# A change to a kernel

A Trainium2 kernel in Tile for eight cores. Each change is traced through the code before it is run; then its result is given, and at the end why.

## The inputs

From the reference program:

~~~python
kernel_name = 'mk_seq_postln_d1_jaxref_r4_67778f'
~~~

The reference program's inputs, by name, type and shape, before any split over the cores:

~~~text
L0_attn_x: bfloat16 [8, 512, 256]
L0_attn_Wqkv: bfloat16 [256, 768]
L0_attn_Wo: bfloat16 [256, 256]
L0_attn_bo: bfloat16 [256]
L0_ffn_ln1_w: bfloat16 [256]
L0_ffn_ln1_b: bfloat16 [256]
L0_ffn_w_qkv: bfloat16 [256, 768]
L0_ffn_w_proj: bfloat16 [256, 256]
L0_ffn_ln2_w: bfloat16 [256]
L0_ffn_ln2_b: bfloat16 [256]
L0_ffn_gate_w: bfloat16 [256, 8]
L0_ffn_gate_b: bfloat16 [8]
L0_ffn_w1: bfloat16 [8, 256, 1024]
L0_ffn_w2: bfloat16 [8, 1024, 256]
~~~

## The kernel

This version passes the check below. Parts that the changes do not touch are left out, as marked.

~~~python
import math
import numpy as np
import concourse.bass as bass
from concourse import mybir
from concourse.libnrt import PhysicalAddress, get_dma_mask_from_physical, logical_to_physical_core_id
A = mybir.ActivationFunctionType
ALU = mybir.AluOpType
AX = mybir.AxisListType
BF = mybir.dt.bfloat16
FP = mybir.dt.float16
F32 = mybir.dt.float32
I32 = mybir.dt.int32
T, D, H, HD, E, HID = 512, 256, 16, 16, 8, 1024
NT = T // 128
CORES = ("core_a", "core_b", "hbm")
def input_shard_spec():
    return {"L0_attn_x": (CORES, None, None)}
def _tables():
    half = HD // 2
    inv = 1.0 / 10000.0 ** (np.arange(half, dtype=np.float32) / np.float32(half))
    tok = np.arange(T, dtype=np.float32).reshape(128, NT).T.reshape(-1)
    ang = tok[None, :] * inv[:, None]
    c, s = np.cos(ang), np.sin(ang)
    ct = np.concatenate([c, c], 0)
    st = np.concatenate([-s, s], 0)
    return np.concatenate([np.tile(ct, (8, 1)), np.tile(st, (8, 1))], 1).astype(np.float32)
def kernel(tc, ins, outs):
# ... lines 28 to 33 left out
    rev = np.tile(E - np.arange(E, dtype=np.float32), (128, 1))
# ... lines 35 to 38 left out
    iota_d = nc.inline_tensor(np.concatenate([np.tile(0.0 + np.arange(T), (128, 1)), eye], 1).astype(np.float16), name="iota_d")
    EPS = 1e-5
    with tc.sbuf_pool(name="w", bufs=1) as wp:
        mats = wp.tile([128, 3, 128], BF, name="mats")
        nc.sync.dma_start(out=mats[:, 0:2], in_=mats_d[:, 0:256].rearrange("p (a b) -> p a b", a=2))
        x = wp.tile([128, NT, D], BF, name="x")
        xv = ins["L0_attn_x"][0].rearrange("(p t) d -> p t d", t=NT)
        nc.scalar.dma_start(out=x[:, 0:2], in_=xv[:, 0:2])
        wqkv = wp.tile([128, 2, 3 * D], BF, name="wqkv")
# ... lines 48 to 50 left out
        rope = wp.tile([128, 2, T], BF, name="rope")
        nc.scalar.dma_start(out=x[:, 2:4], in_=xv[:, 2:4])
        nc.sync.dma_start(out=rope[:], in_=rope_d[:].rearrange("p (a b) -> p a b", a=2))
        eyef = wp.tile([128, 142], F32, name="eyef")
# ... lines 55 to 58 left out
        iotah = wp.tile([128, T + 128], FP, name="iotah")
        nc.sync.dma_start(out=iotah[:], in_=iota_d[:])
        iota, eyeh = iotah[:, 0:T], iotah[:, T:T + 128]
        wo = wp.tile([128, 2, D], BF, name="wo")
        nc.sync.dma_start(out=wo[:], in_=ins["L0_attn_Wo"][:, :].rearrange("(k p) n -> p k n", p=128))
        bo = wp.tile([128, D], BF, name="bo")
        nc.sync.dma_start(out=bo[:], in_=ins["L0_attn_bo"][:].rearrange("(o n) -> o n", o=1).to_broadcast([128, D]))
        lnrow = wp.tile([8, 128], BF, name="lnrow")
        for i, n in enumerate(("ln1_w", "ln1_b", "ln2_w", "ln2_b")):
            nc.sync.dma_start(out=lnrow[2 * i:2 * i + 2, :], in_=ins["L0_ffn_" + n][:].rearrange("(k p) -> k p", p=128))
        wqkv2 = wp.tile([128, 2, 3 * D], BF, name="wqkv2")
        nc.sync.dma_start(out=wqkv2[:], in_=ins["L0_ffn_w_qkv"][:, :].rearrange("(k p) n -> p k n", p=128))
        wpj = wp.tile([128, 2, D], BF, name="wpj")
        nc.sync.dma_start(out=wpj[:], in_=ins["L0_ffn_w_proj"][:, :].rearrange("(k p) n -> p k n", p=128))
        gw = wp.tile([128, 2, E], BF, name="gw")
        nc.sync.dma_start(out=gw[:], in_=ins["L0_ffn_gate_w"][:, :].rearrange("(k p) n -> p k n", p=128))
        gb = wp.tile([1, E], BF, name="gb")
        nc.sync.dma_start(out=gb[:], in_=ins["L0_ffn_gate_b"][:].rearrange("(o n) -> o n", o=1))
        w1 = wp.tile([128, E, 2, HID], BF, name="w1")
        w2 = wp.tile([128, E, 8, D], BF, name="w2")
        for e in range(E):
            nc.sync.dma_start(out=w1[:, e], in_=ins["L0_ffn_w1"][e].rearrange("(k p) h -> p k h", p=128))
            nc.sync.dma_start(out=w2[:, e], in_=ins["L0_ffn_w2"][e].rearrange("(k p) h -> p k h", p=128))
        pid = nc.sync.partition_id()
        nc.scalar.preload_act_table_set("natural_log_exp_and_others")
        eps = wp.tile([128, 2], F32, name="eps")
        nc.vector.memset(eps[:, 0:1], 1e-6)
        nc.vector.memset(eps[:, 1:2], EPS)
        mhalf = wp.tile([128, 4], F32, name="mhalf")
        nc.gpsimd.memset(mhalf[:], -0.5)
        onesr = wp.tile([1, 128], BF, name="onesr")
        nc.vector.memset(onesr[:], 1.0)
        onesb = wp.tile([128, 128], BF, name="onesb")
        nc.gpsimd.memset(onesb[:], 1.0)
        onesh = wp.tile([128, 128], FP, name="onesh")
        nc.gpsimd.memset(onesh[:], 1.0)
        onesm = wp.tile([128, 128], FP, name="onesm")
        nc.gpsimd.memset(onesm[:], 1.0 / D)
        one8 = wp.tile([128, E], F32, name="one8")
        nc.gpsimd.memset(one8[:], 1.0)
        cz = wp.tile([128, E + 1], F32, name="cz")
        nc.gpsimd.memset(cz[:], 0.0)
        vaug1, vaug2 = [], []
        for h in range(2):
            v_ = wp.tile([128, 2, H, 17], BF, name=f"vaug1_{h}")
            nc.gpsimd.memset(v_[:, :, :, 16:17], 1.0)
            vaug1.append(v_)
        for h in range(2):
            v_ = wp.tile([128, 2, H, 17], FP, name=f"vaug2_{h}")
            nc.gpsimd.memset(v_[:, :, :, 16:17], 1.0)
            vaug2.append(v_)
        wsw = wp.tile([128, 2, 2, 16, 2, 8], BF, name="wsw")
        wv4 = wqkv[:, :, 0:512].rearrange("p k (s h c i) -> p k s h c i", s=2, c=2, i=8)
        def swap(m, eng):
            hs = slice(8 * m, 8 * m + 8)
            for k in range(2):
                for c in range(2):
                    eng.tensor_copy(wsw[:, k, :, hs, c, :], wv4[:, k, :, hs, 1 - c, :])
        xb = wp.tile([128, NT, D], FP, name="xb")
        swap(0, nc.vector)
        swap(1, nc.gpsimd)
        nc.gpsimd.tensor_tensor(xb[:], x[:], bo[:].unsqueeze(1).to_broadcast([128, NT, D]), ALU.add)
        wsw2 = wsw[:].rearrange("p k s h c i -> p k (s h c i)")
        def forward(safe):
            a_cm, r_cm = tc.sbuf_pool(name="a", bufs=1), tc.sbuf_pool(name="r", bufs=3)
            ap = a_cm.__enter__()
            rp = r_cm.__enter__()
            rsum = ap.tile([128, 2, NT, H], F32, name="rsum")
            QUADS = [(m, par) for m in range(2) for par in range(2)]
            at_cm = tc.sbuf_pool(name="at", bufs=1)
            atp = at_cm.__enter__()
            x1 = atp.tile([128, NT, D], F32, name="x1")
            x2 = ap.tile([128, NT, D], F32, name="x2")
            x3 = ap.tile([128, NT, D], F32, name="x3")
            z2h = [ap.tile([128, 2, D], FP, name=f"z2h{h}") for h in range(2)]
            lnc = ap.tile([128, 8], F32, name="lnc")
            hT = [atp.tile([128, 2, 256], FP, name=f"hT{h}") for h in range(2)]
            xT = [atp.tile([128, 2, 256], BF, name=f"xT{h}") for h in range(2)]
            O1 = [atp.tile([128, 2, D], BF, name=f"O1_{h}") for h in range(2)]
            O2 = [atp.tile([128, 2, D], FP, name=f"O2_{h}") for h in range(2)]
            KQ = [[atp.tile([128, 2, 256], BF, name=f"k1_{m}{h}") for h in range(2)] for m in range(2)]
            KT = [[KQ[m][h][:, 0] for h in range(2)] for m in range(2)]
            QT = [[[atp.tile([128, 256], BF, name=f"q1_{m}{c}{h}") for h in range(2)] for c in range(2)] for m in range(2)]
            KT2 = [[atp.tile([128, 256], FP, name=f"k2_{m}{h}") for h in range(2)] for m in range(2)]
            QT2 = [[[atp.tile([128, 256], FP, name=f"q2_{m}{c}{h}") for h in range(2)] for c in range(2)] for m in range(2)]
            x1g = ap.tile([128, NT, E], F32, name="x1g")
            good = ap.tile([128, 5], F32, name="good")
            ghl = ap.tile([128, 2, 2, E], FP, name="ghl")
            cbt = ap.tile([128, E], F32, name="cbt")
            wg = ap.tile([128, 2, 2, E], FP, name="wg")
            ohb = ap.tile([128, NT, E], BF, name="ohb")
            ohl = ap.tile([128, NT, E], BF, name="ohl")
            yts = [ap.tile([128, 2, T], BF, name=f"yt{i}") for i in range(3)]
            ps_cm = tc.psum_pool(name="ps", bufs=3)
            psp = ps_cm.__enter__()
            pm_cm = tc.psum_pool(name="pm", bufs=1)
            pmp = pm_cm.__enter__()
            def misc(shape, dt=F32):
                return pmp.tile(shape, dt, tag="m", name="m", bufs=1)
            def one(tag, shape, dt=F32):
                return (psp if tag == "s" else pmp).tile(shape, dt, tag=tag, name=tag, **({} if tag == "s" else {"bufs": 1}))
            def scores(KT, QT, ai, m, par, qh, kp):
                ss = [psp.tile([128, 2, 2, 256], F32, tag="s", name="s") for _ in range(2)]
                for kk in range(2):
                    for g in range(4):
                        r = slice(32 * g, 32 * g + 32)
                        nc.tensor.matmul(ss[g // 2][:, g % 2, kk, :], KT[m][kp][r, kk * 128:(kk + 1) * 128], QT[m][par][qh][r, :], start=True, stop=True)
                out = []
                for u in range(2):
                    P = atp.tile([128, 2, 2, 256], BF, tag="P", name="P", bufs=18)
                    nc.scalar.activation(P[:], ss[u][:], A.Exp, scale=0.25)
                    out.append(P)
                return out
            def values(Ps, V, O, ai, m, par, qh):
                last = ai == 1 and qh == 1 and m == 1 and par == 1
                av = one("av", [128, 2, 4, 17])
                rec = rp.tile([128, 2, 4], F32, tag="rec", name="rec")
                Ov = O[qh][:].rearrange("p t (m g c i) -> p t m g c i", m=2, c=2, i=16)
                for tt in range(2):
                    for g in range(4):
                        h = m * 8 + 2 * g + par
                        for kt in range(NT):
                            nc.tensor.matmul(av[:, tt, g, :], Ps[kt // 2][g // 2][:, g % 2, kt % 2, tt * 128:(tt + 1) * 128], V[kt // 2][:, kt % 2, h, :], start=(kt == 0), stop=(kt == NT - 1))
                    if last:
                        nc.vector.reciprocal(rec[:, tt], av[:, tt, :, 16])
                        nc.vector.tensor_tensor(Ov[:, tt, m, :, par, :], av[:, tt, :, 0:16], rec[:, tt, :].unsqueeze(2).to_broadcast([128, 4, 16]), ALU.mult)
                    if tt == 0:
                        yield
                if not last:
                    nc.vector.reciprocal(rec[:], av[:, :, :, 16])
                for tt in range(0 if last else 2):
                    nc.vector.tensor_tensor(Ov[:, tt, m, :, par, :], av[:, tt, :, 0:16], rec[:, tt, :].unsqueeze(2).to_broadcast([128, 4, 16]), ALU.mult)
                den = rsum[:, ai].rearrange("p t (m c g) -> p t m c g", m=2, c=2)[:, 2 * qh:2 * qh + 2, m, par, :]
                nc.vector.tensor_copy(den, av[:, :, :, 16])
                yield
            def rsqrt(outp, inp):
                nc.gpsimd.tensor_tensor(outp, inp, mhalf[:, 0:inp.shape[1]], ALU.pow)
            def stats(mv, src):
                st = rp.tile([128, 6], F32, tag="st", name="st")
                nc.vector.bn_stats(st[:], src)
                nc.vector.bn_aggr(mv, st[:])
            def norm(out, src, mv, r):
                nc.vector.tensor_scalar(out, src, mv, r, ALU.subtract, ALU.mult)
            def xtr(h, tag):
                m_ = one(tag, [128, 2, 2, 128], BF)
                for k in range(2):
                    for t in range(2):
                        nc.tensor.transpose(m_[:, k, t, :], x[:, 2 * h + t, k * 128:(k + 1) * 128], identb)
                nc.vector.tensor_copy(xT[h][:].rearrange("p a b -> p (a b)"), m_[:].rearrange("p k a b -> p (k a b)"))
            def prep(m, h, ta, tb):
# ... lines 209 to 216 left out
                sq = rp.tile([128, 2, 256], BF, tag="sq", name="sq")
                if m == 0:
                    nc.scalar.activation(sq[:], pA[:], A.Square)
                tt = rp.tile([128, 2, 2, 256], BF, tag="tt", name="tt")
                nc.vector.tensor_tensor(tt[:, 1], pB[:], rc[1], ALU.mult)
                nc.vector.tensor_tensor(tt[:, 0], pA[:], rc[0], ALU.mult)
                q = rp.tile([128, 2, 256], BF, tag="q", name="q")
# ... lines 224 to 228 left out
                l = rp.tile([128, 2, 256], F32, tag="l", name="l")
                nc.scalar.activation(l[:], ms[:], A.Ln, bias=eps[:, 0:1])
                rr = rp.tile([128, 2, 256], BF, tag="rr", name="rr")
                nc.scalar.activation(rr[:], l[:], A.Exp, scale=-0.5)
                kq = KQ[m][h]
                nc.vector.tensor_tensor(kq[:], q[:], rr[:], ALU.mult)
                for par in range(2):
                    nc.vector.tensor_scalar(QT[m][par][h][:], kq[:, 1], eyef[:, 128 + par:129 + par], None, ALU.mult)
                yield
            def vproj(h):
                mv_ = one(("m", "av")[h], [128, 2, D])
                for t in range(2):
                    for k in range(2):
                        nc.tensor.matmul(mv_[:, t, :], xT[h][:, k, t * 128:(t + 1) * 128], wqkv[:, k, 512:768], start=(k == 0), stop=(k == 1))
                nc.vector.tensor_copy(vaug1[h][:, :, :, 0:16], mv_[:].rearrange("p t (h i) -> p t h i", h=H))
            def gate_prep():
                m_ = misc([128, 8], BF)
                nc.tensor.transpose(m_[:], lnrow[:], mats[0:8, 0, 0:8])
                nc.vector.tensor_copy(lnc[:], m_[:])
                mt = misc([128, 2, 2, 128], BF)
                for k in range(2):
                    for c in range(2):
                        nc.tensor.transpose(mt[:, c, k, :], wpj[:, k, c * 128:(c + 1) * 128], identb)
                wt = rp.tile([128, 2, 2, 128], BF, tag="wt", name="wt", bufs=1)
                nc.vector.tensor_copy(wt[:], mt[:])
                gp = rp.tile([128, 2, 2, E], F32, tag="gp", name="gp", bufs=1)
                for k in range(2):
                    nc.vector.tensor_scalar(gp[:, 0, k, :], gw[:, k, :], lnc[:, 4 + k:5 + k], None, ALU.mult)
                    nc.vector.tensor_scalar(gp[:, 1, k, :], gw[:, k, :], lnc[:, 6 + k:7 + k], None, ALU.mult)
                gh = rp.tile([128, 2, 2, 2, E], FP, tag="gh", name="gh", bufs=1)
                nc.vector.tensor_copy(gh[:, 0], gp[:])
                nc.vector.tensor_tensor(gh[:, 1], gp[:], gh[:, 0], ALU.subtract)
                yield
                mg = misc([128, 2, E])
                for c in range(2):
                    for i in range(4):
                        nc.tensor.matmul(mg[:, c, :], (onesm, onesh)[c][:], gh[:, i // 2, c, i % 2, :], start=(i == 0), stop=(i == 3 and c == 0))
                nc.tensor.matmul(mg[:, 1, :], onesr[:], gb[:], start=False, stop=True)
                nc.vector.tensor_copy(cbt[:], mg[:, 1, :])
                gpp = rp.tile([128, 2, E], F32, tag="gpp", name="gpp", bufs=1)
# ... lines 269 to 271 left out
                nc.vector.tensor_tensor(ghl[:, 1], gpp[:], ghl[:, 0], ALU.subtract)
                yield
                mw = misc([128, 2, E])
                for k in range(2):
# ... lines 276 to 278 left out
                nc.vector.tensor_tensor(wg[:, 1], mw[:], wg[:, 0], ALU.subtract)
                yield
            def vproj2(qh, tag):
                mv_ = one(tag, [128, 2, D])
                for tt in range(2):
                    for k in range(2):
                        nc.tensor.matmul(mv_[:, tt, :], hT[qh][:, k, tt * 128:(tt + 1) * 128], wqkv2[:, k, 512:768], start=(k == 0), stop=(k == 1))
                nc.vector.tensor_copy(vaug2[qh][:, :, :, 0:16], mv_[:].rearrange("p t (h i) -> p t h i", h=H))
            def post1(qh):
                t0 = 2 * qh
                ta = "m" if qh == 0 else "av"
                u = misc([128, 2, D])
                nc.tensor.matmul(u[:].rearrange("p a b -> p (a b)"), eyeh, xb[:, t0:t0 + 2, :].rearrange("p a b -> p (a b)"), start=True, stop=False)
                yield
                mo = one("av", [128, 2, 2, 128], BF)
                for tt in range(2):
                    for k in range(2):
                        nc.tensor.transpose(mo[:, k, tt, :], O1[qh][:, tt, k * 128:(k + 1) * 128], identb)
                oT = rp.tile([128, 2, 2, 128], BF, tag="oT", name="oT")
                nc.vector.tensor_copy(oT[:], mo[:])
                yield
                for tt in range(2):
                    for k in range(2):
                        nc.tensor.matmul(u[:, tt, :], oT[:, k, tt, :], wo[:, k, :], start=False, stop=(tt == 1 and k == 1))
                mv = rp.tile([128, 2, 2], F32, tag="mv", name="mv")
                for tt in range(2):
                    stats(mv[:, tt, :], u[:, tt, :])
                vv = rp.tile([128, 4], F32, tag="vv", name="vv")
                rs = rp.tile([128, 4], F32, tag="rs", name="rs")
                nc.gpsimd.tensor_scalar(vv[:, 0:2], mv[:, :, 1], 1.0 + EPS, EPS * EPS, ALU.mult, ALU.add)
                rsqrt(rs[:, 0:2], vv[:, 0:2])
                nc.gpsimd.tensor_scalar(vv[:, 2:4], mv[:, :, 1], EPS, None, ALU.add)
                rsqrt(rs[:, 2:4], vv[:, 2:4])
                z = rp.tile([128, 2, D], FP, tag="z", name="z")
                for tt in range(2):
                    norm(z[:, tt, :], u[:, tt, :], mv[:, tt, 0:1], rs[:, tt:tt + 1])
                for tt in range(2):
                    norm(x1[:, t0 + tt, :], u[:, tt, :], mv[:, tt, 0:1], rs[:, 2 + tt:3 + tt])
                yield
                mz = one(ta, [128, 2, 2, 128], FP)
                for tt in range(2):
                    for k in range(2):
                        nc.tensor.transpose(mz[:, k, tt, :], z[:, tt, k * 128:(k + 1) * 128], eyeh)
                for k in range(2):
                    nc.vector.tensor_scalar(hT[qh][:, k, :], mz[:, k].rearrange("p a b -> p (a b)"), lnc[:, k:k + 1], lnc[:, 2 + k:3 + k], ALU.mult, ALU.add)
                yield
                for m in range(2):
                    ps = one("m" if m == 0 else ta, [128, 2, 256])
                    for s_ in range(2):
                        off = (1 - s_) * 256 + m * 128
                        for k in range(2):
                            nc.tensor.matmul(ps[:, s_, :], wqkv2[:, k, off:off + 128], hT[qh][:, k, :], start=(k == 0), stop=(k == 1))
                    nc.vector.tensor_copy(KT2[m][qh][:], ps[:, 0, :])
                    for par in range(2):
                        nc.vector.tensor_scalar(QT2[m][par][qh][:], ps[:, 1, :], eyef[:, 128 + par:129 + par], None, ALU.mult)
                    yield
                if qh == 1:
                    vproj2(1, "m")
                    yield
            def x1gate(qh):
                t0 = 2 * qh
                mx_ = misc([128, 2, 2, 128])
                for tt in range(2):
                    for k in range(2):
                        nc.tensor.transpose(mx_[:, k, tt, :], x1[:, t0 + tt, k * 128:(k + 1) * 128], identf)
                    if tt == 0:
                        yield
                xf = rp.tile([128, 2, 2, 2, 128], FP, tag="xf", name="xf", bufs=1)
                nc.vector.tensor_copy(xf[:, 0], mx_[:])
                nc.vector.tensor_tensor(xf[:, 1], mx_[:], xf[:, 0], ALU.subtract)
                yield
                ml = misc([128, 2, E])
                for tt in range(2):
                    for i, (k, a, b) in enumerate((k, a, b) for a, b in ((0, 0), (0, 1), (1, 0)) for k in range(2)):
                        nc.tensor.matmul(ml[:, tt, :], xf[:, a, k, tt, :], ghl[:, b, k, :], start=(i == 0), stop=(i == 5))
                nc.vector.tensor_copy(x1g[:, t0:t0 + 2, :], ml[:])
                yield
            def post2(qh):
                t0 = 2 * qh
                mv = rp.tile([128, 2, 2], F32, tag="mv", name="mv")
                rs = rp.tile([128, 4], F32, tag="rs", name="rs")
                def project(oT, u, lp, tt):
                    for k in range(2):
                        nc.tensor.matmul(u, oT(k), wpj[:, k, :], start=(k == 0), stop=(k == 1))
                    for i, (k, c) in enumerate(((0, 0), (1, 0), (0, 1), (1, 1))):
                        nc.tensor.matmul(lp[:, tt, :], oT(k), wg[:, c, k, :], start=(i == 0), stop=(i == 3))
                def resid(u, tt):
                    nc.vector.tensor_tensor(x2[:, t0 + tt, :], u, x1[:, t0 + tt, :], ALU.add)
                    stats(mv[:, tt, :], x2[:, t0 + tt, :])
                def finite():
                    if not safe:
                        nc.vector.tensor_scalar(good[:, 3 + qh:4 + qh], mv[:, 0, 1:2], mv[:, 1, 1:2], 1e30, ALU.add, ALU.is_lt)
                if qh == 0:
                    mo = misc([128, 2, 2, 128], FP)
                    for tt in range(2):
                        for k in range(2):
                            nc.tensor.transpose(mo[:, k, tt, :], O2[qh][:, tt, k * 128:(k + 1) * 128], eyeh)
                    oT = rp.tile([128, 2, 2, 128], FP, tag="oT2", name="oT2")
                    nc.vector.tensor_copy(oT[:], mo[:])
                    yield
                    u = misc([128, 2, D])
                    lp = one("av", [128, 2, E])
                    for tt in range(2):
                        project(lambda k: oT[:, k, tt, :], u[:, tt, :], lp, tt)
                    for tt in range(2):
                        resid(u[:, tt, :], tt)
                    finite()
                    vv = rp.tile([128, 4], F32, tag="vv", name="vv")
                    nc.gpsimd.tensor_scalar(vv[:, 0:2], mv[:, :, 1], EPS, None, ALU.add)
                    rsqrt(rs[:, 0:2], vv[:, 0:2])
                else:
                    oTs = []
                    for tt in range(2):
                        mo = psp.tile([128, 2, 128], FP, tag="s", name="s")
                        for k in range(2):
                            nc.tensor.transpose(mo[:, k, :], O2[qh][:, tt, k * 128:(k + 1) * 128], eyeh)
                        oTt = rp.tile([128, 2, 128], FP, tag=f"oT2{tt}", name=f"oT2{tt}", bufs=1)
                        if tt == 0:
                            nc.vector.tensor_copy(oTt[:], mo[:])
                        else:
                            nc.scalar.copy(oTt[:], mo[:])
                        oTs.append(oTt)
                    lp = one("av", [128, 2, E])
                    us = []
                    for tt in range(2):
                        u = psp.tile([128, D], F32, tag="s", name="s")
                        project(lambda k: oTs[tt][:, k, :], u[:], lp, tt)
                        us.append(u)
                    for tt in range(2):
                        resid(us[tt][:], tt)
                    finite()
                    yield
                    lv = rp.tile([128, 2], F32, tag="lv", name="lv", bufs=1)
                    nc.scalar.activation(lv[:], mv[:, :, 1], A.Ln, bias=eps[:, 1:2])
                    nc.scalar.activation(rs[:, 0:2], lv[:], A.Exp, scale=-0.5)
                l1 = rp.tile([128, 2, E], F32, tag="l1", name="l1")
                nc.vector.tensor_tensor(l1[:], lp[:], x1g[:, t0:t0 + 2, :], ALU.add)
                lg = rp.tile([128, 2, E], F32, tag="lg", name="lg")
                for tt in range(2):
                    nc.vector.scalar_tensor_tensor(lg[:, tt, :], l1[:, tt, :], rs[:, tt:tt + 1], cbt[:], ALU.mult, ALU.add)
                mx = rp.tile([128, 2], F32, tag="mx", name="mx")
                nc.vector.tensor_reduce(mx[:], lg[:], AX.X, ALU.max)
                oh = rp.tile([128, 2, E], F32, tag="oh", name="oh")
                for tt in range(2):
                    nc.vector.scalar_tensor_tensor(oh[:, tt, :], lg[:, tt, :], mx[:, tt:tt + 1], revc, ALU.is_ge, ALU.mult)
                mi = rp.tile([128, 2], F32, tag="mi", name="mi")
                nc.vector.tensor_reduce(mi[:], oh[:], AX.X, ALU.max)
                nc.vector.tensor_tensor(ohb[:, t0:t0 + 2, :], revc.unsqueeze(1).to_broadcast([128, 2, E]), mi[:].unsqueeze(2).to_broadcast([128, 2, E]), ALU.is_equal)
                nc.vector.tensor_tensor(ohl[:, t0:t0 + 2, :], revc.unsqueeze(1).to_broadcast([128, 2, E]), mi[:].unsqueeze(2).to_broadcast([128, 2, E]), ALU.is_lt)
                if qh == 0:
                    for tt in range(2):
                        norm(z2h[qh][:, tt, :], x2[:, t0 + tt, :], mv[:, tt, 0:1], rs[:, tt:tt + 1])
                else:
                    nmr = rp.tile([128, 2], F32, tag="nmr", name="nmr", bufs=1)
                    nc.vector.scalar_tensor_tensor(nmr[:], mv[:, :, 0], -1.0, rs[:, 0:2], ALU.mult, ALU.mult)
                    for tt in range(2):
                        nc.scalar.activation(z2h[qh][:, tt, :], x2[:, t0 + tt, :], A.Identity, bias=nmr[:, tt:tt + 1], scale=rs[:, tt:tt + 1])
                nc.gpsimd.tensor_tensor(x3[:, t0:t0 + 2, :], x2[:, t0:t0 + 2, :], x1[:, t0:t0 + 2, :], ALU.add)
                yield
            def sane(i, part):
                n = part.shape[1]
                ge = rp.tile([128, 4 * H], F32, tag="ge", name="ge", bufs=2)
                nc.vector.tensor_scalar(ge[:, 0:n], part, 1e-30, None, ALU.is_ge)
                nc.vector.scalar_tensor_tensor(ge[:, 0:n], part, 1e34, ge[:, 0:n], ALU.is_le, ALU.mult)
                nc.vector.tensor_reduce(good[:, i:i + 1], ge[:, 0:n], AX.X, ALU.min)
            def attend_max(ai):
                K_, Q_, V_, O_ = (KT, KT2)[ai], (QT, QT2)[ai], (vaug1, vaug2)[ai], (O1, O2)[ai]
                for h in range(H):
                    m, g, par = h // 8, (h % 8) // 2, h % 2
                    r = slice(32 * g, 32 * g + 32)
                    for half in range(2):
                        S = psp.tile([128, 2, 2, 256], F32, tag="s", name="s")
                        for tt in range(2):
                            for kp in range(2):
                                nc.tensor.matmul(S[:, tt, kp, :], Q_[m][par][half][r, tt * 128:(tt + 1) * 128], K_[m][kp][r, :], start=True, stop=True)
                        mx = rp.tile([128, 2, 2], F32, tag="smx", name="smx", bufs=2)
                        nc.vector.tensor_reduce(mx[:, 0, :], S[:].rearrange("p t a b -> p t (a b)"), AX.X, ALU.max)
                        nc.vector.tensor_scalar(mx[:, 1, :], mx[:, 0, :], -0.25, None, ALU.mult)
                        P = atp.tile([128, 2, 2, 256], BF, tag="P", name="P", bufs=18)
                        Pv = P[:].rearrange("p a b c -> p a (b c)")
                        for tt in range(2):
                            nc.scalar.activation(Pv[:, tt, :], S[:, tt].rearrange("p a b -> p (a b)"), A.Exp, bias=mx[:, 1, tt:tt + 1], scale=0.25)
                        pt = misc([128, 2, NT, 128], BF)
                        for tt in range(2):
                            for kt in range(NT):
                                nc.tensor.transpose(pt[:, tt, kt, :], Pv[:, tt, kt * 128:(kt + 1) * 128], identb)
                        PTs = atp.tile([128, 2, 2, 256], BF, tag="P", name="P", bufs=18)
                        Pt = PTs[:].rearrange("p a b (c d) -> p a (b c) d", c=2)
                        nc.vector.tensor_copy(Pt, pt[:])
                        av = one("av", [128, 2, 17])
                        for tt in range(2):
                            for kt in range(NT):
                                nc.tensor.matmul(av[:, tt, :], Pt[:, tt, kt, :], V_[kt // 2][:, kt % 2, h, :], start=(kt == 0), stop=(kt == NT - 1))
                        rec = rp.tile([128, 2], F32, tag="srec", name="srec", bufs=2)
                        nc.vector.reciprocal(rec[:], av[:, :, 16])
                        nc.vector.tensor_tensor(O_[half][:, :, h * 16:(h + 1) * 16], av[:, :, 0:16], rec[:].unsqueeze(2).to_broadcast([128, 2, 16]), ALU.mult)
            def drain(*gens):
                for g in gens:
                    for _ in g:
                        pass
            ET = mybir.EngineType
            if not safe:
                bk_cm = tc.block(schedule_with_timeline_sim=True)
                bk_cm.__enter__()
# ... lines 483 to 485 left out
            U = [(0, m, par, qh) for qh in range(2) for m, par in QUADS] + [(1, m, par, qh) for qh in range(2) for m, par in QUADS]
# ... lines 487 to 490 left out
            def pair(n):
                u, kp = order[n]
                ai, m, par, qh = U[u]
                Ps.setdefault(u, []).append(scores((KT, KT2)[ai], (QT, QT2)[ai], ai, m, par, qh, kp))
            AVG = {}
            def av(u):
                if u not in AVG:
                    ai, m, par, qh = U[u]
                    AVG[u] = values(Ps[u], (vaug1, vaug2)[ai], (O1, O2)[ai], ai, m, par, qh)
                return AVG[u]
            def step(g, n=1):
                for _ in range(n):
                    next(g, None)
            def clear():
                for y_ in yts:
                    nc.gpsimd.memset(y_[:], 0.0)
            def busy(to, n):
                for _ in range(n):
                    nc.tensor.matmul(to, onesb[:], rope[:, 0, :], start=True, stop=True)
            if safe:
                clear()
                xtr(0, "m")
                xtr(1, "av")
                drain(*[prep(m, h, "m", "av") for m in range(2) for h in range(2)])
                vproj(0)
                vproj(1)
                drain(gate_prep())
                attend_max(0)
                drain(post1(0), post1(1))
                vproj2(0, "av")
                attend_max(1)
                drain(x1gate(0), x1gate(1), post2(0), post2(1))
            else:
                xtr(0, "m")
                p00, p01 = prep(0, 0, "s", "s"), prep(0, 1, "s", "av")
                p10, p11, gp = prep(1, 0, "m", "av"), prep(1, 1, "m", "av"), gate_prep()
                c0, c1 = post1(0), post1(1)
                g0, g1, d0, d1 = x1gate(0), x1gate(1), post2(0), post2(1)
                step(p00, 2)
                xtr(1, "av")
                step(p00)
                step(p01, 3)
                step(p10, 2)
                fill = {
                    0: [(p11, 1)], 1: [(p11, 1), (p10, 1)], 2: [vproj], 3: [(p11, 1), vproj],
                    4: [0, 0, (gp, 1)], 5: [1, 1], 6: [(gp, 1)], 7: [(gp, 1), 2, 2],
                    8: [3, 3], 9: [(c0, 2)], 10: [(c0, 1)], 11: [4, 4],
                    12: [5, 5, (c0, 1)], 13: [(c0, 1)], 14: [(c0, 1)], 15: [6, 6, (c1, 1)],
                    16: ["v0", 7, 7], 17: [(c1, 1)], 18: [(c1, 1)], 19: [(c1, 2)],
                    20: [(c1, 1)], 21: [(c1, 1), (g0, 1)], 22: [(g0, 1), 8, 8], 23: [(g0, 1), 9, 9],
                    24: [10, 10], 25: [11, 11], 26: [(d0, 1)], 27: [(d0, 1)], 28: [(g1, 1), 12, 12], 29: [(g1, 1), 13, 13],
                    30: [(g1, 1)], 31: [14, 14, 15, 15, (d1, 2)],
                }
                vh = [0, 1]
                for n in range(32):
                    pair(n)
                    for f in fill[n]:
                        if f is vproj:
                            vproj(vh.pop(0))
                        elif f == "v0":
                            vproj2(0, "av")
                        elif isinstance(f, int):
                            step(av(f))
                        else:
                            step(*f)
                    if n == 11:
                        clear()
                    if n == 28:
                        sane(0, rsum[:, 0].rearrange("p t h -> p (t h)"))
                        sane(1, rsum[:, 1, 0:2, :].rearrange("p t h -> p (t h)"))
                sane(2, rsum[:, 1, 2:4, :].rearrange("p t h -> p (t h)"))
            mc = misc([128, NT + 2, E])
            def spread(w, oh, t, a, b, **kw):
                nc.tensor.matmul(mc[:, a:b, :], w, oh[:, t:t + 1, :].to_broadcast([128, b - a, E]), **kw)
            idle = psp.tile([128, T], F32, tag="s", name="s")
            for t in range(NT):
                if t == 2 and not safe:
                    busy(idle[:], 7)
                spread(onesb[:], ohl, t, 0, NT + 2, start=(t == 0), stop=False)
                spread(onesb[:], ohb, t, t + 2, NT + 2, start=False, stop=False)
                spread(trib, ohb, t, t + 1, t + 2, start=False, stop=(t == NT - 1))
            if not safe:
                ms_cm.__exit__(None, None, None)
                bk_cm.__exit__(None, None, None)
            mm_cm = tc.manual_schedule(engines={ET.PE, ET.DVE, ET.Activation, ET.Pool})
            mm_cm.__enter__()
            first = ap.tile([1, 1], FP, name="first")
            nc.scalar.activation(first[:], z2h[1][0:1, 1, 0:1], A.Gelu_apprx_tanh)
            sl8 = ap.tile([128, NT, E], F32, name="sl8")
            nc.vector.tensor_tensor(sl8[:], mc[:, 1:NT + 1, :], ohb[:], ALU.mult)
            slot = ap.tile([128, NT], F32, name="slot")
            nc.vector.tensor_reduce(slot[:], sl8[:], AX.X, ALU.add)
            cnt = ap.tile([1, 2, E], I32, name="cnt")
            nc.vector.tensor_copy(cnt[:, 1, :], mc[0:1, 0, :])
            size = ap.tile([1, E], F32, name="size")
# ... lines 586 to 589 left out
            at_cm.__exit__(None, None, None)
            mo_cm = tc.sbuf_pool(name="mo", bufs=1)
            mop = mo_cm.__enter__()
            def loads(et, row, lo):
                return nc.values_load_multi_w_load_instructions(cnt[0:1, row, :], engines=[et], min_val=lo, max_val=T, skip_runtime_bounds_check_because="counts of T rows and their partial sums")[1]
            def shapes(eng, vals, dims):
                rs_ = [eng.shape_register(i) for i in range(E)]
                for i in range(0, E, 4):
                    eng.move_shape(rs_[i:i + 4], [dims(v) for v in vals[i:i + 4]])
                return rs_
            obs = [mop.tile([128, D], BF, name=f"ob{t}") for t in range(NT)]
            ev = [mop.tile([128, 8, D], BF, name=f"ev{t}") for t in range(NT)]
            G8 = [list(range(8))]
            ys = mop.tile([128, 2, 2 * T], BF, name="ys")
            xs = mop.tile([128, 2, 2 * T], BF, name="xs")
            nc.gpsimd.memset(xs[:, :, T:2 * T], 0.0)
            xe = [mop.tile([128, 2, T], BF, name=f"xe{e}") for e in range(4)]
            x3h = mop.tile([128, NT, D], FP, name="x3h")
            nc.gpsimd.tensor_copy(x3h[:], x3[:])
            gm = mop.tile([128, 1], BF, name="gm")
            Pf = [mop.tile([128, T], BF, name=f"Pf{t}") for t in range(NT)]
            dg = [mop.tile([128, 2, 128], FP, name=f"dg{t}") for t in range(2)]
            slb = mop.tile([128, T], FP, name="slb")
            PT = mop.tile([128, NT, T], BF, name="PT")
            py_cm, ph_cm, pc_cm = (tc.psum_pool(name=n, bufs=1) for n in ("py", "ph", "pc"))
            pp = py_cm.__enter__()
            yp = [pp.tile([128, T], F32, name=f"yp{d}") for d in range(2)]
            pp = ph_cm.__enter__()
            hp = [pp.tile([128, 2, T], F32, name=f"hp{i}") for i in range(3)]
# ... lines 619 to 627 left out
            if not safe:
                fl = mop.tile([128, 16], BF, name="fl")
                fls = mop.tile([128, 8, 16], BF, name="fls")
# ... lines 631 to 638 left out
            def slices(*es):
                for e in es:
                    nc.vector.tensor_copy(xe[e % 4][:], xs[:, :, bass.ds(baseV[e], T)])
# ... lines 642 to 651 left out
            hb = [mop.tile([128, 8, T], BF, name=f"hb{i}") for i in range(2)]
            def up(e, mps):
                for mp in mps:
                    h = hp[(4 * e + mp) % 3]
                    for mi_ in range(2):
                        mt = 2 * mp + mi_
                        for k in range(2):
                            nc.tensor.matmul(h[:, mi_, :].shape_from_register(srP[e]), w1[:, e, k, mt * 128:(mt + 1) * 128], xe[e % 4][:, k, :].shape_from_register(srP[e]), start=(k == 0), stop=(k == 1))
                    nc.scalar.activation(hb[e % 2][:, 2 * mp:2 * mp + 2, :].shape_from_register(srA[e]), h[:].shape_from_register(srA[e]), A.Gelu_apprx_tanh)
            def down(e, d):
                for kh in range(8):
                    nc.tensor.matmul(yp[d][:].shape_from_register(srP[e]), w2[:, e, kh, d * 128:(d + 1) * 128], hb[e % 2][:, kh, :].shape_from_register(srP[e]), start=(kh == 0), stop=(kh == 7))
                nc.vector.tensor_copy(yts[e % 3][:, d, :].shape_from_register(srV[e]), yp[d][:].shape_from_register(srV[e]))
                if d == 1:
                    nc.vector.tensor_copy(ys[:, :, bass.ds(baseV[e], T)], yts[e % 3][:])
# ... lines 667 to 684 left out
            yy = [mop.tile([128, D], BF, name=f"yy{j}") for j in range(NT)]
            us = [pp.tile([128, D], F32, name=f"u{t}") for t in range(NT)]
            for t in range(NT):
                nc.tensor.matmul(us[t][:], eyeh, x3h[:, t, :], start=True, stop=False)
            for j in range(NT):
                y = pp.tile([128, D], BF, tag="c", name="c", bufs=2)
# ... lines 691 to 693 left out
            mv = mop.tile([128, NT, 2], F32, name="mvf")
            rs = mop.tile([128, NT], F32, name="rsf")
            lv = mop.tile([128, NT], F32, name="lvf")
            nmr = mop.tile([128, NT], F32, name="nmrf")
            def combine(t):
                for j in range(NT):
                    nc.tensor.matmul(us[t][:], PT[:, j, t * 128:(t + 1) * 128], yy[j][:], start=False, stop=(j == NT - 1))
                stats(mv[:, t, :], us[t])
            def rstd(t):
                nc.scalar.activation(lv[:, t:t + 1], mv[:, t, 1:2], A.Ln, bias=eps[:, 1:2])
                nc.scalar.activation(rs[:, t:t + 1], lv[:, t:t + 1], A.Exp, scale=-0.5)
            def finish(t):
                if t % 2 == 0:
                    norm(obs[t][:], us[t][:], mv[:, t, 0:1], rs[:, t:t + 1])
                else:
                    nc.vector.scalar_tensor_tensor(nmr[:, t:t + 1], mv[:, t, 0:1], -1.0, rs[:, t:t + 1], ALU.mult, ALU.mult)
                    nc.scalar.activation(obs[t][:], us[t][:], A.Identity, bias=nmr[:, t:t + 1], scale=rs[:, t:t + 1])
# ... lines 711 to 722 left out
            with tc.collective(replica_groups=G8, shared_outs=shared, sems=2 * NT) as cc:
# ... lines 724 to 728 left out
                else:
                    for arm in tc.SwitchCoreId([ET.Pool]):
# ... lines 731 to 737 left out
                        else:
                            cc.wait_entry_barrier(synchronizes=shared)
                            for t in range(NT):
                                for g, part in enumerate((range(1, 4), range(4, 8))):
                                    cc.wait_inc(cc.sems[2 * t + g], sum(bin(mask[q]).count("1") for q in part), acquire=[ev[t][:, part[0]:part[-1] + 1, :]])
            mm_cm.__exit__(None, None, None)
            def store(t, lo, hi):
                nc.sync.dma_start(out=ov[:, lo:hi, t, :], in_=ev[t][:, lo:hi, :] if lo else obs[t][:].unsqueeze(1))
# ... lines 746 to 762 left out
        bad = wp.tile([1, 1], I32, name="bad")
# ... lines 764 to 768 left out
~~~

## The check

Each version is built for the chip and then run in the instruction-level simulator with its race detector on. The run must end, and the outputs must be finite and agree with the reference within bounds. A version can fail by a data race, a semaphore race, a deadlock, NaN or inf, wrong values, a read of memory that it has not written, or a refusal by the build. The simulator fills memory that was never written with NaN and refuses most reads of bytes that still belong to an earlier tile. Tile gives a tile its slot at its first write; tiles of one tag take their slots in the order in which the code first writes them, while other ready work may be reordered; a deadlock over slots is found when the kernel is built.

## Change 1, to the kernel above

~~~diff
--- before.py
+++ after.py
@@ -81,7 +81,8 @@
             nc.sync.dma_start(out=w2[:, e], in_=ins["L0_ffn_w2"][e].rearrange("(k p) h -> p k h", p=128))
         pid = nc.sync.partition_id()
         nc.scalar.preload_act_table_set("natural_log_exp_and_others")
-        eps = wp.tile([128, 2], F32, name="eps")
+        eps = wp.tile([128, 3], F32, name="eps")
+        nc.vector.memset(eps[:, 2:3], EPS * EPS)
         nc.vector.memset(eps[:, 0:1], 1e-6)
         nc.vector.memset(eps[:, 1:2], EPS)
         mhalf = wp.tile([128, 4], F32, name="mhalf")
@@ -142,7 +143,7 @@
             KT2 = [[atp.tile([128, 256], FP, name=f"k2_{m}{h}") for h in range(2)] for m in range(2)]
             QT2 = [[[atp.tile([128, 256], FP, name=f"q2_{m}{c}{h}") for h in range(2)] for c in range(2)] for m in range(2)]
             x1g = ap.tile([128, NT, E], F32, name="x1g")
-            good = ap.tile([128, 5], F32, name="good")
+            good = ap.tile([128, 4 * NT * H + 2], BF, name="good")
             ghl = ap.tile([128, 2, 2, E], FP, name="ghl")
             cbt = ap.tile([128, E], F32, name="cbt")
             wg = ap.tile([128, 2, 2, E], FP, name="wg")
@@ -286,6 +287,7 @@
                 nc.vector.tensor_copy(vaug2[qh][:, :, :, 0:16], mv_[:].rearrange("p t (h i) -> p t h i", h=H))
             def post1(qh):
                 t0 = 2 * qh
+                fast = qh == 1 and not safe
                 ta = "m" if qh == 0 else "av"
                 u = misc([128, 2, D])
                 nc.tensor.matmul(u[:].rearrange("p a b -> p (a b)"), eyeh, xb[:, t0:t0 + 2, :].rearrange("p a b -> p (a b)"), start=True, stop=False)
@@ -305,30 +307,59 @@
                     stats(mv[:, tt, :], u[:, tt, :])
                 vv = rp.tile([128, 4], F32, tag="vv", name="vv")
                 rs = rp.tile([128, 4], F32, tag="rs", name="rs")
-                nc.gpsimd.tensor_scalar(vv[:, 0:2], mv[:, :, 1], 1.0 + EPS, EPS * EPS, ALU.mult, ALU.add)
-                rsqrt(rs[:, 0:2], vv[:, 0:2])
+                if fast:
+                    lv = rp.tile([128, 2], F32, tag="lv", name="lv", bufs=1)
+                    nc.scalar.activation(lv[:], mv[:, :, 1], A.Ln, scale=1.0 + EPS, bias=eps[:, 2:3])
+                    nc.scalar.activation(rs[:, 0:2], lv[:], A.Exp, scale=-0.5)
+                else:
+                    nc.gpsimd.tensor_scalar(vv[:, 0:2], mv[:, :, 1], 1.0 + EPS, EPS * EPS, ALU.mult, ALU.add)
+                    rsqrt(rs[:, 0:2], vv[:, 0:2])
                 nc.gpsimd.tensor_scalar(vv[:, 2:4], mv[:, :, 1], EPS, None, ALU.add)
                 rsqrt(rs[:, 2:4], vv[:, 2:4])
-                z = rp.tile([128, 2, D], FP, tag="z", name="z")
-                for tt in range(2):
-                    norm(z[:, tt, :], u[:, tt, :], mv[:, tt, 0:1], rs[:, tt:tt + 1])
+                zs = []
+                for tt in range(2):
+                    z = rp.tile([128, D], FP, tag=f"z{tt}", name=f"z{tt}", bufs=2)
+                    if fast and tt == 0:
+                        nmr = rp.tile([128, 1], F32, tag="nmz", name="nmz", bufs=1)
+                        nc.vector.scalar_tensor_tensor(nmr[:], mv[:, tt, 0:1], -1.0, rs[:, tt:tt + 1], ALU.mult, ALU.mult)
+                        nc.scalar.activation(z[:], u[:, tt, :], A.Identity, bias=nmr[:], scale=rs[:, tt:tt + 1])
+                    else:
+                        norm(z[:], u[:, tt, :], mv[:, tt, 0:1], rs[:, tt:tt + 1])
+                    zs.append(z)
                 for tt in range(2):
                     norm(x1[:, t0 + tt, :], u[:, tt, :], mv[:, tt, 0:1], rs[:, 2 + tt:3 + tt])
                 yield
-                mz = one(ta, [128, 2, 2, 128], FP)
-                for tt in range(2):
+                if fast:
+                    mzs = [one("s", [128, 2, 128], FP) for k in range(2)]
+                    for tt in range(2):
+                        for k in range(2):
+                            nc.tensor.transpose(mzs[k][:, tt, :], zs[tt][:, k * 128:(k + 1) * 128], eyeh)
+                    nc.scalar.activation(hT[qh][:, 0, :], mzs[0][:].rearrange("p a b -> p (a b)"), A.Identity, scale=lnc[:, 0:1], bias=lnc[:, 2:3])
+                    nc.vector.tensor_scalar(hT[qh][:, 1, :], mzs[1][:].rearrange("p a b -> p (a b)"), lnc[:, 1:2], lnc[:, 3:4], ALU.mult, ALU.add)
+                else:
+                    mz = one(ta, [128, 2, 2, 128], FP)
+                    for tt in range(2):
+                        for k in range(2):
+                            nc.tensor.transpose(mz[:, k, tt, :], zs[tt][:, k * 128:(k + 1) * 128], eyeh)
                     for k in range(2):
-                        nc.tensor.transpose(mz[:, k, tt, :], z[:, tt, k * 128:(k + 1) * 128], eyeh)
-                for k in range(2):
-                    nc.vector.tensor_scalar(hT[qh][:, k, :], mz[:, k].rearrange("p a b -> p (a b)"), lnc[:, k:k + 1], lnc[:, 2 + k:3 + k], ALU.mult, ALU.add)
-                yield
+                        nc.vector.tensor_scalar(hT[qh][:, k, :], mz[:, k].rearrange("p a b -> p (a b)"), lnc[:, k:k + 1], lnc[:, 2 + k:3 + k], ALU.mult, ALU.add)
+                yield
+                def project(out, off):
+                    for k in range(2):
+                        nc.tensor.matmul(out, wqkv2[:, k, off:off + 128], hT[qh][:, k, :], start=(k == 0), stop=(k == 1))
+                if fast:
+                    pk = [one("s", [128, 256]), one("av", [128, 256])]
+                    for m in range(2):
+                        project(pk[m][:], 256 + m * 128)
+                        nc.vector.tensor_copy(KT2[m][qh][:], pk[m][:])
+                    yield
                 for m in range(2):
                     ps = one("m" if m == 0 else ta, [128, 2, 256])
-                    for s_ in range(2):
-                        off = (1 - s_) * 256 + m * 128
-                        for k in range(2):
-                            nc.tensor.matmul(ps[:, s_, :], wqkv2[:, k, off:off + 128], hT[qh][:, k, :], start=(k == 0), stop=(k == 1))
-                    nc.vector.tensor_copy(KT2[m][qh][:], ps[:, 0, :])
+                    if not fast:
+                        project(ps[:, 0, :], 256 + m * 128)
+                    project(ps[:, 1, :], m * 128)
+                    if not fast:
+                        nc.vector.tensor_copy(KT2[m][qh][:], ps[:, 0, :])
                     for par in range(2):
                         nc.vector.tensor_scalar(QT2[m][par][qh][:], ps[:, 1, :], eyef[:, 128 + par:129 + par], None, ALU.mult)
                     yield
@@ -367,7 +398,7 @@
                     stats(mv[:, tt, :], x2[:, t0 + tt, :])
                 def finite():
                     if not safe:
-                        nc.vector.tensor_scalar(good[:, 3 + qh:4 + qh], mv[:, 0, 1:2], mv[:, 1, 1:2], 1e30, ALU.add, ALU.is_lt)
+                        nc.vector.tensor_scalar(good[:, 4 * NT * H + qh:4 * NT * H + qh + 1], mv[:, 0, 1:2], mv[:, 1, 1:2], 1e30, ALU.add, ALU.is_lt)
                 if qh == 0:
                     mo = misc([128, 2, 2, 128], FP)
                     for tt in range(2):
@@ -437,10 +468,8 @@
                 yield
             def sane(i, part):
                 n = part.shape[1]
-                ge = rp.tile([128, 4 * H], F32, tag="ge", name="ge", bufs=2)
-                nc.vector.tensor_scalar(ge[:, 0:n], part, 1e-30, None, ALU.is_ge)
-                nc.vector.scalar_tensor_tensor(ge[:, 0:n], part, 1e34, ge[:, 0:n], ALU.is_le, ALU.mult)
-                nc.vector.tensor_reduce(good[:, i:i + 1], ge[:, 0:n], AX.X, ALU.min)
+                nc.gpsimd.tensor_scalar(good[:, i:i + n], part, 1e-30, None, ALU.is_ge)
+                nc.gpsimd.tensor_scalar(good[:, i + n:i + 2 * n], part, 1e34, None, ALU.is_le)
             def attend_max(ai):
                 K_, Q_, V_, O_ = (KT, KT2)[ai], (QT, QT2)[ai], (vaug1, vaug2)[ai], (O1, O2)[ai]
                 for h in range(H):
@@ -536,9 +565,9 @@
                     4: [0, 0, (gp, 1)], 5: [1, 1], 6: [(gp, 1)], 7: [(gp, 1), 2, 2],
                     8: [3, 3], 9: [(c0, 2)], 10: [(c0, 1)], 11: [4, 4],
                     12: [5, 5, (c0, 1)], 13: [(c0, 1)], 14: [(c0, 1)], 15: [6, 6, (c1, 1)],
-                    16: ["v0", 7, 7], 17: [(c1, 1)], 18: [(c1, 1)], 19: [(c1, 2)],
-                    20: [(c1, 1)], 21: [(c1, 1), (g0, 1)], 22: [(g0, 1), 8, 8], 23: [(g0, 1), 9, 9],
-                    24: [10, 10], 25: [11, 11], 26: [(d0, 1)], 27: [(d0, 1)], 28: [(g1, 1), 12, 12], 29: [(g1, 1), 13, 13],
+                    16: [7, 7], 17: [(c1, 1)], 18: [(c1, 1)], 19: [(c1, 2)],
+                    20: ["v0", (c1, 1)], 21: [(c1, 1)], 22: [(c1, 1), 8, 8], 23: [(g0, 1), 9, 9],
+                    24: [(g0, 1), 10, 10], 25: [(g0, 1), 11, 11], 26: [(d0, 1)], 27: [(d0, 1)], 28: [(g1, 1), 12, 12], 29: [(g1, 1), 13, 13],
                     30: [(g1, 1)], 31: [14, 14, 15, 15, (d1, 2)],
                 }
                 vh = [0, 1]
@@ -557,8 +586,8 @@
                         clear()
                     if n == 28:
                         sane(0, rsum[:, 0].rearrange("p t h -> p (t h)"))
-                        sane(1, rsum[:, 1, 0:2, :].rearrange("p t h -> p (t h)"))
-                sane(2, rsum[:, 1, 2:4, :].rearrange("p t h -> p (t h)"))
+                        sane(2 * NT * H, rsum[:, 1, 0:2, :].rearrange("p t h -> p (t h)"))
+                sane(3 * NT * H, rsum[:, 1, 2:4, :].rearrange("p t h -> p (t h)"))
             mc = misc([128, NT + 2, E])
             def spread(w, oh, t, a, b, **kw):
                 nc.tensor.matmul(mc[:, a:b, :], w, oh[:, t:t + 1, :].to_broadcast([128, b - a, E]), **kw)
~~~

### Trace

1. The diff, hunk by hunk.
 - `eps` grows to [128,3], and column 2 is memset to EPS*EPS.
 - `good` goes from [128,5] F32 to [128,258] BF (4*4*16+2).
 - `post1` gets `fast` (qh 1, not safe). It adds Ln/Exp into `rs[:, 0:2]` using tag `lv`, z tags `z0`/`z1` (bufs 2), `nmz`, and one z on ScalarE. It also adds `mzs` in PSUM tag `s`, split hT writes, `pk` in `s` and `av`, and one more yield.
 - `finite` writes columns 256+qh.
 - `sane` becomes two gpsimd compares into `good`, and tag `ge` goes.
 - `fill` entries 16 and 20 to 25 change.
 - The offsets of the `sane` calls become 0, 128 and 192.

2. Coverage of `good`. The reader is in a left-out part, so a read of the whole tile has to be survivable.
 - `sane(0, ...)` has n=64 and writes 0:64 and 64:128.
 - `sane(128, ...)` has n=2*16=32 and writes 128:160 and 160:192.
 - `sane(192, ...)` has n=32 and writes 192:224 and 224:256.
 - `finite` writes 256 and 257.
 All 258 columns are written once each. Each value is 0 or 1, exact in BF, where the old `tensor_reduce` also gave 0 or 1. The printed `gm` is a [128,1] BF tile, which suits a reduction of such flags, but its source lines are not printed and nothing is concluded from them.

3. Are the compares legal? Input `rsum` is SBUF F32, output SBUF BF, engine GpSimd. No PSUM operand is involved, which is the restriction the Trainium skill's PSUM page puts on GpSimd. The form with `None` as second scalar is already issued on gpsimd as `vv[:, 2:4] ... EPS, None, ALU.add`. A NaN sum fails `is_ge`, so one flag is 0 as before.
 `rsum[:, 0]` is complete once unit 7 steps at n=16, and `rsum[:, 1, 0:2]` once unit 11 steps at n=25. Both precede n=28. The last call follows units 14 and 15 at n=31.

4. The new rsqrt. `nc.scalar.activation(lv[:], mv[:, :, 1], A.Ln, scale=1.0 + EPS, bias=eps[:, 2:3])` gives ln(var*(1+EPS)+EPS²). Exp at -0.5 gives its inverse root, the same formula as the Pool path. The bias column is written by the new memset. `vv[:, 0:2]` stays unwritten in the fast case; does anything read it? Only `rsqrt(rs[:, 2:4], vv[:, 2:4])` follows, so no. Ln and Exp share the preloaded `natural_log_exp_and_others`. The Trainium skill's ScalarE page measures exp at up to 165 ULP, about 2e-5 relative, below fp16 rounding of z.

5. z on ScalarE. `nmr` = -mean*rs, and Identity with scale `rs[:, tt:tt + 1]` gives (u-mean)*rs, equal to `norm`. `nmz` is written before its read. `rs` has ScalarE writing columns 0:2 and Pool 2:4, disjoint. ScalarE reads `u[:, 0, :]` while VectorE reads `u[:, 1, :]`, both inside one 2 KiB bank. Is that a collision? The Trainium skill's PSUM page says even two reads collide there. Tile serializes same-bank accesses of two engines within a tensor, so an edge orders them; `pA`, read by Square and by VectorE, is the same situation.

6. `mzs`. Two [128,2,128] FP tiles of tag `s`, whose slot is 2*2*256*4 = 4096 bytes, two banks. Three slots take six banks; `m` and `av` take one each, total eight as before. Transposes go FP to FP, 128 elements each, starting at even offsets, so every 2-byte pair is aligned. First writes are mzs[0] then mzs[1], in list order. Columns: k=0 uses `lnc` 0 and 2, k=1 uses 1 and 3, matching `lnc[:, k]` and `lnc[:, 2+k]`. gate_prep is partly left out, but `nc.vector.tensor_copy(lnc[:], m_[:])` is printed and runs at n=4.

7. K and Q projections. The old s_=0 offset was 256+m*128 and s_=1 was m*128; `project(pk[m][:], 256 + m * 128)` and `project(ps[:, 1, :], m * 128)` match. In the fast case `ps[:, 0, :]` is neither written nor read. `hT[1]` has both halves written before. Each accumulation chain finishes before another starts in its bank, so `start` clears nothing live.

8. Yields of `post1(1)`. Fast: u; oT; z/x1; hT; KT2; QT2 m=0; QT2 m=1; vproj2: eight. Steps in `fill`: 15, 17, 18, 19 twice, 20, 21, 22: eight. For qh 0 the count is six, and entries 9 (two), 10, 12, 13, 14 give six. `x1gate(0)` needs three and has 23, 24, 25; `post2(0)` starts at 26, after `x1g` is written.

9. Slot `m` (one slot). n=15 to 18: u, finished by the x1 norms. No other taker of `m` is stepped at 16 or 17. Then n=20 ps, n=22 vproj2(1), n=23 to 24 `mx_` (held over one yield; units 9 use `av`, pairs use `s`), n=25 `ml`, n=26 `post2(0)`. In this list no tile waits for one whose reader comes later.

10. Slot `av`. n=16 unit 7, both halves; n=17 mo; n=19 pk[1]; n=20 `"v0"`; n=21 ps; n=22 unit 8, both halves. Every tile is consumed before the next first write in code order.

11. Slots `s`. At n=19: pair's two tiles, mzs[0], mzs[1], pk[0]. Third and later ones wait for Exp reads of already issued pairs, then for the hT writers. Those readers depend on z from n=18, hence on `u`, unit 7 and earlier Exps. All precede in program order, so no cycle arises. `lv` with bufs 1 is reused by `post2(1)` only after `post1(1)`'s Exp has read it.

12. Moved producers. `vaug2[0]` is now written at n=20 and `vaug2[1]` at n=22 ahead of `8, 8`: list order is `(c1, 1), 8, 8`. Unit 8 is the first reader, so both are in time.
 `QT2[0][..][1]` moves from n=19 to n=20 and `QT2[1][..][1]` from 20 to 21. `KT2[0][1]` stays at n=19 and `KT2[1][1]` comes earlier, 20 to 19. Would a pair read QT2 too soon? Only units 12 to 15 use qh 1. `order` is left out; units 8 to 11 are stepped at 22 to 25 and must have their kp=1 pairs by then, while 12 is stepped at 28. Eight pairs for units 8 to 11 fit at 16 to 23, leaving 24 to 31 for 12 to 15. A qh 1 pair at n=20 would break this, but nothing printed shows one.

13. Safe path. `fast` is false, so it uses zs with `mz` and `ps` as before; only the z tiles are split. SBUF: z drops from 3*1024 to 4*512 bytes, `ge` goes, and `good` gains about 500 bytes, so the printed changes add no net pressure.

14. Weighing. No printed line shows a fault. The riskiest accesses are the delayed QT2 half 1 and the full read of `good`. For the latter, the offsets 0, 128, 192 and 256+qh tile all 258 columns. For the former, the fill positions of units 8 to 12 leave room. The remaining doubt is in the unprinted `order` and flag-reading lines. The forecast is a pass.

Verdict before the run: it passes the check (chance of passing: 82 in 100).

### Result

The version passed the check.

## Why change 1 passed

A near version deadlocked:

~~~text
concourse.bass_interp.DeadlockException: Deadlock detected!
Tile m_1182 (needed by I-1183, InstMatmult from kernel.py::286) is waiting for a slot of tag 'm' (without tag= or offset=, a tile's tag is its name) of pool 'pm' (bufs=1); all of that tag's slots are held by m_1165.
If the tiles on a line above must be live at the same time, raise bufs= for their tag or give some of them another tag.
Core 0, ins I-1184, InstMatmult from kernel.py::286 deadlocked waiting for instruction I-1183, InstMatmult from kernel.py::286 to start in instruction I-1184
[cut]
~~~

From that version to this one:

~~~diff
--- before.py
+++ after.py
@@ -567,6 +567,6 @@
                     12: [5, 5, (c0, 1)], 13: [(c0, 1)], 14: [(c0, 1)], 15: [6, 6, (c1, 1)],
                     16: [7, 7], 17: [(c1, 1)], 18: [(c1, 1)], 19: [(c1, 2)],
-                    20: ["v0", (c1, 1)], 21: [(c1, 1), (g0, 1)], 22: [(c1, 1), 8, 8], 23: [(g0, 1), 9, 9],
-                    24: [(g0, 1), 10, 10], 25: [11, 11], 26: [(d0, 1)], 27: [(d0, 1)], 28: [(g1, 1), 12, 12], 29: [(g1, 1), 13, 13],
+                    20: ["v0", (c1, 1)], 21: [(c1, 1)], 22: [(c1, 1), 8, 8], 23: [(g0, 1), 9, 9],
+                    24: [(g0, 1), 10, 10], 25: [(g0, 1), 11, 11], 26: [(d0, 1)], 27: [(d0, 1)], 28: [(g1, 1), 12, 12], 29: [(g1, 1), 13, 13],
                     30: [(g1, 1)], 31: [14, 14, 15, 15, (d1, 2)],
                 }
~~~

`post1(1)` gains a `yield` after its K projections, so its last piece, `vproj2(1, "m")`, is its eighth step rather than its seventh. Tag `m` has one slot, and `x1gate(0)` holds it across a yield: `mx_` gets its tt=0 transposes in one step, its tt=1 transposes and its two VectorE readers in the next. No other `m` tile may be written first between those steps.

In the passing `fill`, 22 takes the eighth step of `c1`; `g0` then runs at 23, 24 and 25. Between 23 and 24 the only new PSUM tiles are unit 9's `av` tile and pair 24's `s` tiles.

The near version starts `g0` at 21 and takes `vproj2(1, "m")` at 22, before `g0`'s second step. Its message has `m_1182`, needed by an `InstMatmult`, waiting while `m_1165` holds the slot. By the line numbers of the diffs, line 286 is the matmul in `vproj2`, whose only `m` call outside the safe path is `vproj2(1, "m")`, so `m_1182` is that call's `mv_`. The last `m` tile first written before it is `mx_`, so `m_1165` is `mx_`: that matmul waits for transposes and readers written after it.

In the kernel before the change, `c1` had seven steps and reached `vproj2(1, "m")` at 21, just before `(g0, 1)` there. The rule, one slot per `bufs=1` tag with first writes in code order, comes from the check's text and the message; it deadlocks here because `tc.manual_schedule` also keeps PE's instructions in the order written, so the tt=1 transposes of `mx_` cannot go ahead of that matmul.

On a chip. No chip run of this version is shown, and a pass in the simulator leaves that open.

The trace in hindsight. Step 9 decided it: "n=22 vproj2(1), n=23 to 24 `mx_`" is the order that the near version breaks, and step 8's count of eight steps, recounted, is what makes it so. Step 1 is false in one detail: it counts entry 23 of `fill` among those that change, and that entry is the same before and after. Step 9's list ends at n=26; after that, `post2(0)` at 26 and 27 finishes each `m` tile inside one step, and `x1gate(1)` holds `mx_` from 28 to 29 with only `av` and `s` tiles between. Step 12 leans on the left-out `order`, and step 2 on the unprinted reader of `good`; the pass settles both for the simulator.

To carry over. When a `yield` is added to a generator that a hand-written table steps, recount its steps to the end and, where an engine's order is fixed, check that it does not first write another tile of a `bufs=1` tag while a tile of that tag is held across another generator's yield and still has instructions of that engine to come.
